# A change to a kernel

A Trainium2 kernel in raw Bass. Each change is traced through the code before it is run; then its result is given, and at the end why.

## The inputs

From the reference program:

~~~python
kernel_name = 'mk_perceiver_d1_seqx_r2_0a805f'
~~~

The reference program's inputs, by name, type and shape:

~~~text
x: float32 [64, 32, 512]
ctx_768: float32 [64, 257, 384]
L0_xattn_w_q: float32 [512, 1024]
L0_xattn_w_k: float32 [384, 1024]
L0_xattn_w_v: float32 [384, 1024]
L0_xattn_w_o: float32 [1024, 512]
L0_xattn_b_o: float32 [512]
L0_attn_w_attn: float32 [512, 1536]
L0_attn_w_proj: float32 [512, 512]
L0_attn_decay_raw: float32 [16]
L0_ffn_w1: float32 [512, 2048]
L0_ffn_b1: float32 [2048]
L0_ffn_w2: float32 [2048, 512]
L0_ffn_b2: float32 [512]
~~~

## The kernel

This version passes the check below. Parts that the changes do not touch are left out, as marked.

~~~python
from contextlib import ExitStack
import concourse.bass as bass
from concourse import mybir
F32 = mybir.dt.float32
F32R = mybir.dt.float32r
F16 = mybir.dt.float16
BF16 = mybir.dt.bfloat16
ALU = mybir.AluOpType
ACT = mybir.ActivationFunctionType
AX = mybir.AxisListType.X
P = 128
BANK = 512
QUAD = 32
HI, LO = 0, 1
# ... lines 15 to 17 left out
B, T, C = 64, 32, 512
S, CC = 257, 384
HX, DX = 16, 64
HS, DS = 16, 32
F = 2048
ROWS = B * T
INNER = HX * DX
DMA = 16
class Room:
# ... lines 27 to 32 left out
    def sb(self, name, shape, dt=F32, side=None):
        return self.stack.enter_context(self.nc.sbuf_tensor(f"{self.name}_{name}", shape, dt, side=side))
    def ring(self, name, n, shape, dt=F32):
        return [self.sb(f"{name}{i}", shape, dt) for i in range(n)]
    def banks(self, name, n):
        t = self.stack.enter_context(
            self.nc.psum_tensor(f"{self.name}_bank_{name}", [P, n, BANK], F32))
        return [t[:, i, :] for i in range(n)]
    def sems(self, *names):
        made = [self.nc.alloc_semaphore(name=f"{self.name}_{n}") for n in names]
        self.used += made
        return made
    def sem_ring(self, name, n):
        return self.sems(*[f"{name}{i}" for i in range(n)])
def f32(ap):
# ... lines 48 to 53 stand in the diff
        made = e.matmul(out, lhsT, rhs, start=n == 0, stop=n == last)
    return made
# ... lines 56 to 61 left out
class Scaled:
    def __init__(self, room, ident, ident_ready, banks, moments, z=(), parts=None, side=None, first=()):
        self.ident, self.ident_ready, self.banks, self.moments = ident, ident_ready, banks, moments
        self.first = first
        tiles = moments.shape[1]
        self.parts = parts or [(0, tiles)]
        self.safe, self.std, self.inv, self.corr, self.minus = (
            room.sb(f"ln_{n}", [P, tiles], side=side)[:] for n in ("safe", "std", "inv", "corr", "minus"))
        self.z, self.place = z, None
        self.steps, self.rooted, self.chain, self.turned, self.hi, self.lo = room.sems(
            "ln_steps", "ln_rooted", "ln_chain", "ln_turned", "ln_hi", "ln_lo")
    def part(self, j):
        return slice(*self.parts[j])
    def home(self, i):
        if i < len(self.first):
            return self.first[i][1]
        return self.place(i) if self.place else self.z[i % len(self.z)]
    def bank(self, i):
        return self.first[i][0] if i < len(self.first) else self.banks[i % len(self.banks)]
    def last_in_bank(self, i):
        if i < len(self.first):
            return None
        if i < len(self.first) + len(self.banks):
            return i % len(self.banks) if self.first else None
        return i - len(self.banks)
    def guard(self, e, j=0):
        at = self.part(j)
        e.tensor_scalar(self.safe[:, at], self.moments[:, at, 1], EPS, None, ALU.add).then_inc(self.steps, 1)
    def finish(self, e, j=0):
        at, n = self.part(j), 7 * j
        safe, inv, corr = self.safe[:, at], self.inv[:, at], self.corr[:, at]
# ... lines 93 to 97 left out
        e.tensor_tensor(corr, corr, safe, ALU.mult).then_inc(self.steps, 1)
        e.wait_ge(self.steps, n + 4)
        e.tensor_scalar(corr, corr, -0.5, 1.5, ALU.mult, ALU.add).then_inc(self.steps, 1)
        e.tensor_scalar(self.minus[:, at], self.moments[:, at, 0], -1.0, None, ALU.mult).then_inc(self.steps, 1)
        e.wait_ge(self.steps, n + 5)
        e.tensor_tensor(inv, inv, corr, ALU.mult).then_inc(self.steps, 1)
    def prepare(self, e, j=0):
        self.guard(e, j)
        self.finish(e, j)
# ... lines 107 to 119 stand in the diff
        if i == 0:
            e.wait_ge(self.ident_ready, 2)
        e.wait_ge(self.chain, i + 1)
        if self.last_in_bank(i) is not None:
            e.wait_ge(self.lo, self.last_in_bank(i) + 1)
# ... lines 125 to 130 stand in the diff
        e.activation(zt[:, HI, :, row:row + P], bank, ACT.Copy).then_inc(self.hi, 1)
    def low(self, e, i, zt, row):
        bank = self.bank(i).rearrange("p (k r) -> p k r", k=C // P)
        e.wait_ge(self.hi, i + 1)
        e.tensor_tensor(zt[:, LO, :, row:row + P], bank, f32(zt[:, HI, :, row:row + P]),
                        ALU.subtract).then_inc(self.lo, 1)
class FirstRows:
    def __init__(self, nc, stack, ident, ident_ready, moments):
        room = stack.enter_context(Room(nc, "p4a"))
        self.group, self.early = 256, 4
# ... lines 141 to 146 left out
            self.zt_next = later.enter_context(nc.sbuf_tensor("p5_zt", [P, 2, C // P, C], F32R))
        self.xs = room.ring("x", 3, [P, C])
        self.x_in = room.sem_ring("x_in", 3)
        self.queried, = room.sems("queried")
        self.norm = Scaled(room, ident, ident_ready, [], moments, z=[room.sb("z", [P, C])[:]],
                           parts=[(0, self.early), (self.early, ROWS // P)])
    def place(self, i):
        tiles = self.group // P
        return self.zts[i // tiles % 2], i % tiles * P
    def project_slice(self, e, wattn, bank, zt, s, first):
        for side in range(2):
            cols = first + (2 * (s % 2) + side) * P
# ... lines 159 to 164 left out
        room = stack.enter_context(Room(nc, "p5a"))
        self.early = 4
        self.w1 = room.sb("w1", [P, 2, C // P, C], F32R, side="right")
        self.zt = room.sb("zt", [P, 2, C // P, self.early * P], F32R, side="right")
        self.norm = Scaled(room, ident, ident_ready, [], moments, parts=[(0, self.early), (self.early, ROWS // P)],
                           side="right")
        self.w_in, = room.sems("w_in")
        self.late_in = room.sem_ring("late_in", 3)
def cross_attention(nc, kept, stack, ident, ident_ready, x_rows, w_q, w_k, w_v, w_o, b_o, ctx_dram, q_dram, o_dram,
                    x1_dram, moments, w_attn, w_proj, w_1, w_2, ffn_dram):
    G = 512
    NR, NQ, KT, NM = G // P, ROWS // G, C // P, INNER // P
    GB = 8
    GR = GB * T
# ... lines 179 to 182 left out
    NT = HX // HT
    NG = B // GB
# ... lines 185 to 187 left out
    KO, NX = INNER // P, GR // P
    EARLY = 6
    with Room(nc, "p2") as room:
        def carve(within, name, shape, dt=F32):
            return within.enter_context(nc.sbuf_tensor(f"p2_{name}", shape, dt))
        with ExitStack() as first:
            wq = carve(first, "wq", [P, 2, KT, INNER], F32R)
            zts = [carve(first, f"zt{i}", [P, 2, KT, G], F32R) for i in range(2)]
            xs = [carve(first, f"x{i}", [P, C])[:] for i in range(4)]
# ... lines 197 to 200 left out
        wattn = carve(kept, "wattn", [P, 2, KT, 3 * C], F32R)
        with ExitStack() as later:
            w2_at_proj = [carve(later, f"w2_at_proj{i}", [P, 2, C], F32R) for i in range(4)]
        wproj = carve(stack, "wproj", [P, 2, KT, C], F32R)
        ahead = FirstRows(nc, stack, ident, ident_ready, moments)
        ahead.w2 = w2_at_proj
# ... lines 207 to 225 left out
        w_raw = [carve(third, f"w_raw{i}", [P, C]) for i in range(4)]
# ... lines 227 to 240 left out
        NQB = len(quads)
# ... lines 242 to 255 left out
        with ExitStack() as later:
            later.enter_context(nc.psum_tensor("p2_bank_first", [P, BANK], F32))
            at_mix = later.enter_context(nc.psum_tensor("p4_bank_mm", [P, 3, BANK], F32))
        ahead.mm = [at_mix[:, i, :] for i in range(3)]
# ... lines 260 to 284 left out
        norm = Scaled(room, ident, ident_ready, b_score[0:2], x_moments, z=z,
                      parts=[(0, NR // 2), (NR // 2, NR), *((g * NR, (g + 1) * NR) for g in range(1, NQ))],
                      first=[(b_score[0], z[0]), (b_score[1], z[1]), (b_probt, z[2]),
                             (b_turn, blocks_in[:].rearrange("p i k c -> p (i k c)")[:, 0:C])])
        ahead.norm.banks = [b_turn]
# ... lines 290 to 297 left out
        odd_got, shifted, turned, ctxt_hi, ctxt_lo, ctx_hi, ctx_lo = room.sems(
# ... lines 299 to 305 left out
        w_in, o_got, x1_got, x1_gone = (room.sem_ring(n, k) for n, k in (
# ... lines 307 to 309 left out
        ffn_in, ffn_hi, ffn_lo, ffn_out = room.sems("ffn_in", "ffn_hi", "ffn_lo", "ffn_out")
        boundary, steps = [], []
# ... lines 312 to 359 left out
            return wo_early[:, :, k, :] if k < EARLY else wo_late[:, :, k - EARLY, :]
# ... lines 361 to 367 stand in the diff
        def last_user(k):
            users = [i for i in range(k) if buffer(i) == buffer(k)]
# ... lines 370 to 377 stand in the diff
            return [j] if 1 <= b % GB <= PER_GROUP and j < len(ffn_blocks) else []
        def later(g):
            return range(KO + g * KT, KO + (g + 1) * KT) if g < 4 else ()
        AHEAD = range(ahead.early)
# ... lines 382 to 386 left out
        def load_block(e, k):
# ... lines 388 to 391 left out
            rows = P // len(blocks[k][0])
# ... lines 393 to 426 left out
        def scaled_at(g, m):
            return [(g + 1) * NR + m - 2] if g + 1 < NQ and 0 <= m - 2 < NR else []
        def turned_at(g, m):
            if g == 0:
                return [NR + 2 * (m - 4), NR + 2 * (m - 4) + 1] if m in (4, 5) else []
            return [(g + 1) * NR + m - 3] if g + 1 < NQ and 0 <= m - 3 < NR else []
        def sync(e):
            def load_x(i):
                if i >= 4:
                    e.wait_ge(norm.chain, i - 3)
                e.dma_start(xs[i % 4], x_rows[i * P:(i + 1) * P, :]).then_inc(x_in[i % 4], DMA)
            def load_query_weights(k):
                e.dma_start(raw[k], w_q[k * P:(k + 1) * P, :]).then_inc(raw_in[k], DMA)
            def store_query(n, g, m):
                rows, cols = slice(m * P, (m + 1) * P), slice(g * G, (g + 1) * G)
# ... lines 442 to 445 left out
            def load_blocks(b):
                if b >= 1:
                    e.wait_ge(turned, KC * b)
                for q in range(NQD):
                    e.dma_start(blocks_in[q * QUAD:(q + 1) * QUAD, :, :, :].rearrange("p i j c -> p i (j c)"),
                                ctx_dram[b, 0:KEYS, q * KC * QUAD:(q + 1) * KC * QUAD].rearrange(
                                    "(i p) n -> p i n", p=QUAD)).then_inc(blocks_got, DMA)
# ... lines 453 to 461 left out
            def load_queries(g, t):
                tile, cols = quads[t % NQB], slice(g * GR, (g + 1) * GR)
# ... lines 464 to 472 left out
                for s in range(2):
                    e.dma_start(f32(tile[:, s]), q_dram[s, 2 * t * P:2 * (t + 1) * P, cols].rearrange(
                        "(u p) r -> p u r", p=P)).then_inc(q_got[t % NQB], DMA)
            def load_ffn_block(j):
                if j % PER_GROUP == 0:
# ... lines 478 to 484 stand in the diff
                e.wait_ge(ffn_lo, j + 1)
                e.dma_start(ffn_dram[j, LO], w_raw[0][:]).then_inc(ffn_out, DMA)
# ... lines 487 to 585 left out
        def gpsimd(e):
# ... lines 587 to 592 left out
            def split_query(g, t):
                n = g * NT + t
                hi, lo = (qo[:, s, 1, :, 4 * t:4 * t + 3:2, :].rearrange("p b h t -> p h b t") for s in (HI, LO))
# ... lines 596 to 613 left out
            def scale(b, tile):
                n = b * NT + tile
                e.wait_ge(inverted, n + 1)
# ... lines 617 to 623 stand in the diff
            make_identity(e, ident, ident_ready)
            e.memset(f32(none[:]), 0.0).then_inc(none_set, 1)
            for i in range(NR // 2):
                norm.scale(e, i, xs[i])
            e.wait_ge(norm.chain, NR)
# ... lines 629 to 656 left out
            for n in range(NG * NX):
                e.wait_ge(x1_got[n % 3], DMA * (n // 3 + 1))
                e.tensor_tensor(x1s[n % 3][:], x1s[n % 3][:], bias[:], ALU.add).then_inc(biased, 1)
# ... lines 660 to 666 stand in the diff
                if n >= 4:
                    e.wait_ge(lowered, n - 3)
                accumulate(e, b_out[n % 4], [t for k in range(KT) for t in three(
                    lambda h, k=k: wq[:, h, k, m * P:(m + 1) * P],
                    lambda h, k=k: zt[:, h, k, :])]).then_inc(projected, 1)
            def project_first():
                for k in range(KT):
# ... lines 674 to 720 left out
            def turn_probs(b, half):
                bank = probs_bank(b, half)
# ... lines 723 to 734 left out
            def mix(b, m):
                i, cols = b % 2, slice(m * P, (m + 1) * P)
# ... lines 737 to 746 left out
            def add_values(g, t, i, side, ks, bank):
                h, cols = 4 * t + 2 * i + side, slice(side * GR, (side + 1) * GR)
                for k in ks:
                    if h == 0:
                        e.wait_ge(out_lo, KC * (g * GB + GB - 1) + k + 1)
                    both, high = wv[:, k, h, :, :].rearrange("p s d -> p (s d)"), wv[:, k, h, HI, :]
# ... lines 753 to 776 left out
            def project_queries(g, t, j):
                tile = quads[t % NQB]
                top, low = slice(0, DX), slice(DX, P)
                e.wait_ge(q_got[t % NQB], 2 * DMA * (g * len(range(t % NQB, NT, NQB)) + t // NQB + 1))
                for m in range(KC):
                    cols = slice(m * P, (m + 1) * P)
# ... lines 783 to 785 left out
                    for i in range(2):
                        part = slice(i * GR, (i + 1) * GR)
                        for n, (a, b) in enumerate(((HI, HI), (HI, LO), (LO, HI))):
                            first = e.matmul(even[:, part], wk[top, a, 2 * t + i, cols], tile[top, b, i, :],
# ... lines 790 to 1036 left out
        def vector(e):
# ... lines 1038 to 1149 left out
            for g in range(NG + 1):
# ... lines 1151 to 1162 left out
                for b in range(g * GB, (g + 1) * GB):
                    first, second, last = b == g * GB, b == g * GB + 1, b == (g + 1) * GB - 1
# ... lines 1165 to 1230 left out
        with nc.Block() as block:
            block.tensor(tensor)
            block.scalar(scalar)
            block.vector(vector)
# ... lines 1235 to 1241 stand in the diff
    NB = P // T
    HG = P // DS
    NM = HS // HG
    SCALE = 1.0 / float(DS) ** 0.5
    parts = [slice(j * QUAD, (j + 1) * QUAD) for j in range(NB)]
    GF = 512
    NRF, NG, KF = GF // P, ROWS // GF, F // P
    NF = NG * KF
    SETS = 4
    LAG = 4
# ... lines 1252 to 1257 left out
    with Room(nc, "p4") as room:
        def over(within, name, shape, dt=F32):
            return within.enter_context(nc.sbuf_tensor(f"p5_{name}", shape, dt))
        zts, xs, x_in, norm = ahead.zts, ahead.xs, ahead.x_in, ahead.norm
        ys = room.ring("y", 3, [P, C])
        w_raw = room.sb("w_raw", [P, C])
# ... lines 1264 to 1277 left out
        with ExitStack() as later:
            xs_next = [over(later, f"x{i}", [P, C]) for i in range(4)]
# ... lines 1280 to 1298 left out
        blocks = room.stack.enter_context(nc.psum_tensor("p4_bank_blocks", [P, NB, NM, HG, T], F32))
# ... lines 1300 to 1306 left out
        plus, minus, last, base, quarter = (fixed_values[:, i:i + 1] for i in range(5))
        y_in, y_out = (room.sem_ring(n, 3) for n in ("y_in", "y_out"))
        counted, decay_in, made, logged = room.sems("counted", "decay_in", "mask_made", "mask_logged")
        queried = ahead.queried
        q_hi, q_lo, keyed, k_hi, k_lo = room.sems("q_hi", "q_lo", "keyed", "k_hi", "k_lo")
        valued, v_hi, v_lo = room.sems("valued", "v_hi", "v_lo")
        scored, masked, topped, less, exped, summed, inverted, normal, flipped = room.sems(
            "scored", "masked", "topped", "less", "exped", "summed", "inverted", "normal", "flipped")
        p_hi, p_lo, mixed, y_cut, y_hi, y_lo = room.sems("p_hi", "p_lo", "mixed", "y_cut", "y_hi", "y_lo")
# ... lines 1316 to 1321 stand in the diff
        gelu0, gelu1, sloped, scaled, joined, fixed = room.sems(
            "gelu0", "gelu1", "sloped", "scaled", "joined", "fixed")
        h_hi, h_lo, downed, out_cut, out_round, out_done = room.sems(
# ... lines 1325 to 1327 left out
        def next_row(t):
            return [t - NEXT] if 0 <= t - NEXT < after.early else []
# ... lines 1330 to 1348 left out
        def bank_is_free(e, kind, n):
            at = use_at[kind, n]
            if at >= 3:
                was, k = uses[at - 3]
                e.wait_ge(copied[was], k + 1)
        rows = [("x", i) for i in range(NT - after.early)]
        for i in range(after.early):
            rows += [("x", NT - after.early + i), ("n", i)]
        row_at = {row: n for n, row in enumerate(rows)}
        def row_is_in(e, kind, i):
            at = row_at[kind, i]
            e.wait_ge(x_in[at % 3], DMA * (at // 3 + 1))
# ... lines 1361 to 1371 stand in the diff
            k = n - LAG
            if k >= KF and k % KF == 0:
                return []
            return [k - 1, k] if k > KF and k % KF == 1 else [k] if k >= 0 else []
        def spans(n):
            return [(slice(0, GF), n + 1)] if n < NF - 1 else [
# ... lines 1378 to 1381 left out
        LAST_DOWNS = [(k, i) for rows in ((0, 1), (2,), (3,)) for k in (NF - 2, NF - 1) for i in rows]
        def row_is_down(i):
            if i < NT - NRF:
                return NRF * KF * (i // NRF) + NRF * (KF - 1) + i % NRF + 1
            return NRF * (NF - 2) + LAST_DOWNS.index((NF - 1, i % NRF)) + 1
# ... lines 1387 to 1393 stand in the diff
        def x_is_in(e, kind, i):
# ... lines 1395 to 1401 stand in the diff
                if at >= 3:
                    was, k = rows[at - 3]
                    e.wait_ge(norm.chain if was == "x" else after.norm.chain, k + 1)
                if kind == "n":
# ... lines 1406 to 1411 stand in the diff
                    e.wait_ge(y_seen, 2 * (i - 2))
                e.dma_start(ys[i % 3][:], x1_dram[i * P:(i + 1) * P, :]).then_inc(y_in[i % 3], DMA)
            def load_block(k):
                if k in (0, 1, 2, 3):
                    e.wait_ge(scored, NB * NT)
                elif k in (4, 5, 6, 12):
                    e.wait_ge(mixed, NB * (NT - 1))
                elif k in (7, 13):
                    e.wait_ge(mixed, NB * NT)
# ... lines 1421 to 1424 left out
                e.dma_start(f32(w2[k][:]), ffn_dram[F // C * KT + k].rearrange("s p c -> p s c")).then_inc(
                    w2_in[k % WIDE], DMA)
# ... lines 1427 to 1437 stand in the diff
                    e.wait_ge(out_done, count)
                    e.dma_start(out_rows[i * P:(i + 1) * P, at], x_of("y", i)[:, at]).then_inc(out_gone[i % NRF], DMA)
            e.dma_start(dec[:], decay_raw[None, :].to_broadcast([P, HS])).then_inc(decay_in, DMA)
            for i in range(ahead.early, ahead.early + 3):
                load_row("x", i)
            for i in range(3):
# ... lines 1444 to 1452 stand in the diff
                    e.wait_ge(norm.steps, 14)
                    e.dma_start(b1[:], b_1.rearrange("(f p) -> p f", p=P),
# ... lines 1455 to 1460 stand in the diff
                        e.wait_ge(valued, NT)
                        e.wait_ge(keyed, NT)
                    for k in range(KT):
                        e.dma_start(f32(wattn[:, :, k, (c - 1) * C:c * C]), ffn_dram[c * KT + k].rearrange(
                            "s p c -> p s c")).then_inc(after.late_in[c - 1], DMA)
                e.wait_ge(added, t + 1)
                e.dma_start(x2_dram[t * P:(t + 1) * P, :], ys[t % 3][:]).then_inc(y_out[t % 3], DMA)
# ... lines 1468 to 1472 left out
                load_block(k)
# ... lines 1474 to 1491 stand in the diff
        def gpsimd(e):
            def scale_next(i):
                source = row_is_in(e, "n", i)
                if i == 0:
                    e.wait_ge(made, 7)
                else:
                    e.wait_ge(after.norm.turned, i)
# ... lines 1499 to 1522 left out
            for t in range(NT):
# ... lines 1524 to 1537 left out
                if t == SEEN:
                    e.wait_ge(norm.steps, 14)
                    e.memset(plus, MAGIC).then_inc(consts, 1)
                    e.memset(minus, -MAGIC).then_inc(consts, 1)
                    e.memset(last, LAST).then_inc(consts, 1)
                    e.memset(base, -SNAP - LAST).then_inc(consts, 1)
                    e.memset(quarter, STEP - SNAP - LAST).then_inc(consts, 1)
            rest_by_slope(0)
# ... lines 1546 to 1551 stand in the diff
                if kind == "q" and s % 2 == 0:
                    e.wait_ge(norm.lo, NR * (g + 1))
                bank_is_free(e, kind, s)
                ahead.project_slice(e, wattn, bank, zt, s, first).then_inc(done, 1)
            def project_values(n):
                rows = slice(n % NR * P, (n % NR + 1) * P)
# ... lines 1558 to 1561 left out
            def scores(t):
                g, rows = t // NR, slice(t % NR * P, (t % NR + 1) * P)
# ... lines 1564 to 1578 left out
            def mix(t):
# ... lines 1580 to 1584 left out
                for m in range(NM):
                    for n, (a, b) in enumerate(((HI, HI), (HI, LO), (LO, HI))):
                        for j, part in enumerate(parts):
                            made = e.matmul(blocks[:, j, m], vs[t % 4][part, a, m * P:(m + 1) * P],
# ... lines 1589 to 1591 left out
            def project(t):
                bank_is_free(e, "p", t)
# ... lines 1594 to 1602 stand in the diff
                if f == 0:
                    e.wait_ge(after.norm.lo, NRF * (g + 1))
                if n == 0:
                    e.wait_ge(after.w_in, KT * DMA)
                if g == 0 and f > 0 and f % KT == 0:
                    e.wait_ge(after.late_in[f // KT - 1], KT * DMA)
# ... lines 1609 to 1612 left out
            def down(n, rows=range(NRF)):
# ... lines 1614 to 1618 left out
                for i in rows:
                    e.wait_ge(h_lo, spans(n)[-1 if i >= NRF // 2 else 0][1])
                    if f == 0 and g > 0:
                        e.wait_ge(out_cut, (g - 1) * NRF + i + 1)
                    for j, (lhsT, rhs) in enumerate(three(
                            lambda s: ht[n % SETS][:, s, i * P:(i + 1) * P], lambda s: w2[f][:, s, :])):
                        made = e.matmul(b_down[i], lhsT, rhs, start=f == 0 and j == 0, stop=f == KF - 1 and j == 2)
                    made.then_inc(downed, 1)
            for s in range(2):
                project_slice("k", s, C, keyed)
            project_values(0)
# ... lines 1630 to 1637 stand in the diff
                if t == NT - 2:
                    project(t - 2)
                if t == NT - 1:
# ... lines 1641 to 1648 stand in the diff
                    project(t - 2)
                if t + 2 < NT:
# ... lines 1651 to 1658 left out
            for n in range(AHEAD, NF + LAG):
                if n < NF:
                    up(n)
# ... lines 1662 to 1675 stand in the diff
                norm.high(e, i, *ahead.place(i))
            def high_slice(kind, s, tiles, seen, done):
                half = slice(2 * (s % 2), 2 * (s % 2) + 2)
                if s // 2 >= 2:
                    e.wait_ge(scored, NB * NR * (s // 2 - 1))
                e.wait_ge(seen, s + 1)
                e.activation(tiles[s // 2 % 2][:, HI, half, :].rearrange("p m r -> p (m r)"),
                             bank_of(kind, s), ACT.Copy).then_inc(done, 1)
# ... lines 1684 to 1750 left out
            high_values(1)
# ... lines 1752 to 1759 stand in the diff
                if t == SEEN:
# ... lines 1761 to 1766 stand in the diff
                if t + 4 < NT:
# ... lines 1768 to 1777 left out
            ends(1)
# ... lines 1779 to 1791 stand in the diff
                        rounded_sum(done * NRF + i)
                ends(n)
                high_h(n - 1)
            distance(NF - 2)
            ends(NF - 2)
            distance(NF - 1)
# ... lines 1798 to 1803 left out
        def vector(e):
            def low_slice(kind, s, tiles, seen, done):
                half = slice(2 * (s % 2), 2 * (s % 2) + 2)
                hi, lo = (tiles[s // 2 % 2][:, h, half, :].rearrange("p m r -> p (m r)") for h in (HI, LO))
# ... lines 1808 to 1852 left out
            def low_h(k, part=slice(None)):
                for at, count in spans(k)[part]:
                    e.wait_ge(h_hi, count)
# ... lines 1856 to 1864 stand in the diff
                    e.wait_ge(out_done, i - 1)
                if i == 0:
                    e.wait_ge(b2_in, DMA)
                for at, _ in out_spans(i):
                    e.tensor_tensor(sums[i % 2][:, at], b_down[i % NRF][:, at], b2[:, at], ALU.add).then_inc(out_cut, 1)
# ... lines 1870 to 1904 left out
            for t in range(NT):
# ... lines 1906 to 1912 left out
                e.wait_ge(scored, NB * (t + 1))
                for j, part in enumerate(parts):
                    e.scalar_tensor_tensor(
                        out=s[part].rearrange("p h m k -> p (h m) k"),
                        in0=blocks[part, :, :, j, :].rearrange("p h m k -> p (h m) k"),
                        scalar=SCALE, in1=mask[part].rearrange("p h m k -> p (h m) k"),
                        op0=ALU.mult, op1=ALU.add).then_inc(masked, 1)
                e.wait_ge(masked, NB * (t + 1))
# ... lines 1921 to 1928 stand in the diff
                    sums_of(t - 2)
# ... lines 1930 to 1932 left out
                e.wait_ge(exped, t + 1)
# ... lines 1934 to 1939 stand in the diff
                    round_up(0)
                if t >= 2:
# ... lines 1942 to 1948 stand in the diff
            snap(1)
            round_up(2)
# ... lines 1951 to 1954 left out
            for n in range(2, NF - 2):
                g = n // KF
                if n >= LAG:
# ... lines 1958 to 1960 left out
                if n == 3:
# ... lines 1962 to 1968 stand in the diff
                        output(done * NRF + i)
                        down_sum(done * NRF + i + 2)
# ... lines 1971 to 1980 stand in the diff
                    for i in range(2):
                        down_sum(done * NRF + i)
            round_up(NF - 2)
            low_h(NF - 4)
            snap(NF - 2)
            round_up(NF - 1)
# ... lines 1987 to 2008 left out
def build(nc, x, ctx_768, L0_xattn_w_q, L0_xattn_w_k, L0_xattn_w_v, L0_xattn_w_o, L0_xattn_b_o,
          L0_attn_w_attn, L0_attn_w_proj, L0_attn_decay_raw, L0_ffn_w1, L0_ffn_b1, L0_ffn_w2,
# ... lines 2011 to 2013 left out
    q_dram = nc.dram_tensor("q", [2, INNER, ROWS], F32, kind="Internal").ap()
# ... lines 2015 to 2020 stand in the diff
            b1 = later.enter_context(nc.sbuf_tensor("p5_b1", [P, F // P], F32))
            fixed_values = later.enter_context(nc.sbuf_tensor("p5_fixed", [P, 5], F32))
        x1_moments, x2_moments = (kept.enter_context(nc.sbuf_tensor(
            n, [P, ROWS // P, 2], F32)) for n in ("x1_moments", "x2_moments"))
        ident = kept.enter_context(nc.sbuf_tensor("ident", [P, P], F32))
        ident_ready = nc.alloc_semaphore(name="ident_ready")
        with ExitStack() as weights:
            wattn, wproj, ahead, x1_gone, ended = cross_attention(
# ... lines 2029 to 2035 stand in the diff
        "L0_ffn_b1", "L0_ffn_w2", "L0_ffn_b2"]
_OUTS = [((B, T, C), "float32")]
def kernel(**inputs):
# ... lines 2039 to 2053 left out
    got = tuple(r.results[0][f"out_{i}_dram"] for i in range(len(_OUTS)))
    return got[0]
~~~

## The check

Each version is built for the chip and then run in the instruction-level simulator with its race detector on. The run must end, and the outputs must be finite and agree with the reference within bounds. A version can fail by a data race, a semaphore race, a deadlock, NaN or inf, wrong values, a read of memory that it has not written, or a refusal by the build. The simulator fills memory that was never written with NaN and refuses most reads of bytes that still belong to an earlier tile.

## Change 1, to the kernel above

~~~diff
--- before.py
+++ after.py
@@ -48,6 +48,8 @@
     return ap.bitcast(F32)
 def three(a, b):
     return [(a(HI), b(HI)), (a(HI), b(LO)), (a(LO), b(HI))]
+def spread_rows(w, k):
+    return [w[b * P + k * QUAD:b * P + (k + 1) * QUAD] for b in range(P // QUAD)]
 def accumulate(e, out, terms):
     last = len(terms) - 1
     for n, (lhsT, rhs) in enumerate(terms):
@@ -107,13 +109,17 @@
     def root(self, e, j=0):
         e.wait_ge(self.steps, 7 * j + 1)
         e.activation(self.std[:, self.part(j)], self.safe[:, self.part(j)], ACT.Sqrt).then_inc(self.rooted, 1)
-    def scale(self, e, i, x):
+    def scale(self, e, i, x, spread=False):
         for j, (first, _) in enumerate(self.parts):
             if i == first:
                 e.wait_ge(self.steps, 7 * (j + 1))
         if not self.place and i >= max(len(self.z), len(self.first)):
             e.wait_ge(self.turned, i - len(self.z) + 1)
-        e.tensor_scalar(self.home(i), x, self.minus[:, i:i + 1], self.inv[:, i:i + 1],
+        z = self.home(i)
+        if spread:
+            z = z.rearrange("p (k b j) -> p b k j", k=C // P, j=QUAD)
+            x = x.rearrange("p (b k j) -> p b k j", k=C // P, j=QUAD)
+        e.tensor_scalar(z, x, self.minus[:, i:i + 1], self.inv[:, i:i + 1],
                         ALU.add, ALU.mult).then_inc(self.chain, 1)
     def turn(self, e, i):
         bank, z = self.bank(i), self.home(i)
@@ -125,6 +131,12 @@
         for k in range(C // P):
             made = e.transpose(bank[:, k * P:(k + 1) * P], z[:, k * P:(k + 1) * P], self.ident[:])
         made.then_inc(self.turned, 1)
+    def turn_blocks(self, e, i):
+        bank, z = self.bank(i), self.home(i)
+        if self.last_in_bank(i) is not None:
+            e.wait_ge(self.lo, self.last_in_bank(i) + 1)
+        e.transpose(bank.rearrange("p (k a r) -> p a k r", k=C // P, r=QUAD),
+                    z.rearrange("p (a k j) -> p a k j", k=C // P, j=QUAD)).then_inc(self.turned, 1)
     def high(self, e, i, zt, row):
         bank = self.bank(i).rearrange("p (k r) -> p k r", k=C // P)
         e.wait_ge(self.turned, i + 1)
@@ -361,7 +373,7 @@
         blocks = [([head_rows(k // 2 * 4 + k % 2 + i) for i in (0, 2)], wo(k)) for k in range(KO)]
         for c in range(3):
             cols = slice(c * C, (c + 1) * C)
-            blocks += [([w_attn[k * P:(k + 1) * P, cols]], wattn[:, :, k, cols]) for k in range(KT)]
+            blocks += [([w[:, cols] for w in spread_rows(w_attn, k)], wattn[:, :, k, cols]) for k in range(KT)]
         blocks += [([w_proj[k * P:(k + 1) * P, :]], wproj[:, :, k, :]) for k in range(KT)]
         def buffer(k):
             return k % 2 if k < EARLY else (k - EARLY + 2) % 4
@@ -370,8 +382,10 @@
             return users[-1] if users else None
         def pieces(k):
             return sum(len(blocks[i][0]) for i in range(k + 1) if buffer(i) == buffer(k))
-        ffn_blocks = [w_1[k * P:(k + 1) * P, c * C:(c + 1) * C] for c in range(F // C) for k in range(KT)]
-        ffn_blocks += [w_2[k * P:(k + 1) * P, :] for k in range(F // P)]
+        ffn_blocks = [[w[:, c * C:(c + 1) * C] for w in spread_rows(w_1, k)] for c in range(F // C) for k in range(KT)]
+        ffn_blocks += [[w_2[k * P:(k + 1) * P, :]] for k in range(F // P)]
+        def pieces_of_ffn(j):
+            return sum(len(ffn_blocks[i]) for i in range(j + 1))
         PER_GROUP = 5
         def ffn_block_of(b):
             j = b // GB * PER_GROUP + b % GB - 1
@@ -478,7 +492,9 @@
                     e.wait_ge(queried, UNITS * NT * (j // PER_GROUP + 1))
                 else:
                     e.wait_ge(ffn_out, 2 * DMA * j)
-                e.dma_start(w_raw[0][:], ffn_blocks[j]).then_inc(ffn_in, DMA)
+                rows = P // len(ffn_blocks[j])
+                for i, source in enumerate(ffn_blocks[j]):
+                    e.dma_start(w_raw[0][i * rows:(i + 1) * rows, :], source).then_inc(ffn_in, DMA)
             def store_ffn_block(j):
                 e.wait_ge(ffn_hi, j + 1)
                 e.dma_start(ffn_dram[j, HI], w_raw[1][:]).then_inc(ffn_out, DMA)
@@ -617,7 +633,7 @@
                 e.tensor_scalar(probs[n % 6][:, 0:KEYS], probs[n % 6][:, 0:KEYS], small[n % 4][:, 2:3], 1.0,
                                 ALU.mult, ALU.mult).then_inc(normal, 1)
             def split_ffn_block(j):
-                e.wait_ge(ffn_in, DMA * (j + 1))
+                e.wait_ge(ffn_in, DMA * pieces_of_ffn(j))
                 e.tensor_copy(w_raw[1][:].bitcast(F32R), w_raw[0][:]).then_inc(ffn_hi, 1)
                 e.wait_ge(ffn_hi, j + 1)
                 e.tensor_tensor(w_raw[0][:].bitcast(F32R), w_raw[0][:], w_raw[1][:], ALU.subtract).then_inc(ffn_lo, 1)
@@ -660,7 +676,7 @@
                 if n in scaled_at_tile:
                     i = scaled_at_tile[n]
                     e.wait_ge(ahead.x_in[i % 3], DMA * (i // 3 + 1))
-                    ahead.norm.scale(e, i, ahead.xs[i % 3][:])
+                    ahead.norm.scale(e, i, ahead.xs[i % 3][:], spread=True)
         def tensor(e):
             def project(g, m):
                 n, zt = g * NM + m, zts[g % 2]
@@ -1235,7 +1251,7 @@
             block.gpsimd(gpsimd)
             block.sync(sync)
         return wattn, wproj, ahead, x1_gone, [s for s in room.used if s not in x1_gone]
-def last_stages(nc, ahead, after, x1_dram, x1_gone, wattn, wproj, decay_raw, ffn_dram, x2_dram, x2_moments,
+def last_stages(nc, ahead, after, x1_dram, x1_gone, wattn, wproj, decay_raw, ffn_dram, x2_dram, x2_moments, z_dram,
                 b_1, b1, fixed_values, b_2, out_rows, ended):
     G = ahead.group
     NR, NT, KT = G // P, ROWS // P, C // P
@@ -1316,6 +1332,8 @@
         projected, added, y_seen = room.sems("projected", "added", "y_seen")
         nc.clear_and_free_semaphores(ended)
         b1_in, b2_in, consts = room.sems("b1_in", "b2_in", "consts")
+        x_put, n_put, x_blocks, z_in = room.sems("x_put", "n_put", "x_blocks", "z_in")
+        n_blocks = room.sem_ring("n_blocks", 2)
         w2_in, next_in, out_gone = (room.sem_ring(n, k) for n, k in (("w2_in", WIDE), ("next_in", 4), ("out_gone", 4)))
         upped, rounded, absed, left, snapped, apart = room.sems(
             "upped", "rounded", "absed", "left", "snapped", "apart")
@@ -1361,11 +1379,15 @@
             return xs[at % 3][:]
         def first_weights(s, k, f):
             return after.w1[:, s, k, f * P:(f + 1) * P] if f < KT else wattn[:, s, k, (f - KT) * P:(f - KT + 1) * P]
-        def tile_at(n, first):
+        LOADED, ROOTED = 1, 4
+        def row_at_step(n, steps):
             g, f = divmod(n, KF)
-            return [(g + 1) * NRF + (f - first) // 2] if n < NF and g + 1 < NG and f >= first and (
-                f - first) % 2 == 0 and (f - first) // 2 < NRF else []
-        LOADED, SCALED, TURNED = 4, 5, 7
+            return [(g + 1) * NRF + i for i in range(NRF) if n < NF and g + 1 < NG and steps(g)[i] == f]
+        def scaled_at(n):
+            return row_at_step(n, lambda g: (6, 7, 8, 9) if g == 0 else (3, 5, 7, 9))
+        def turned_at(n):
+            return row_at_step(n, lambda g: (9, 10, 11, 13) if g == 0 else (7, 9, 11, 13))
+        homes = [*(x[:] for x in xs), norm.z[0]]
         def done_at(n):
             return [(n - LAG) // KF] if n >= LAG and (n - LAG) % KF == KF - 1 else []
         def downs_at(n):
@@ -1387,7 +1409,6 @@
         x_uses = []
         for n in range(NF + LAG):
             x_uses += [("y", done * NRF + i) for done in done_at(n) for i in range(NRF)]
-            x_uses += [("z", i) for i in tile_at(n, LOADED)]
         x_at = {use: n for n, use in enumerate(x_uses)}
         def x_of(kind, i):
             return xs_next[x_at[kind, i] % len(xs_next)][:]
@@ -1395,7 +1416,7 @@
             at = x_at[kind, i]
             e.wait_ge(next_in[at % len(xs_next)], DMA * (at // len(xs_next) + 1))
         norm.banks = after.norm.banks = turn_bank
-        after.norm.place = lambda i: w_raw[:] if i < after.early else x_of("z", i)
+        after.norm.place = lambda i: w_raw[:] if i < after.early else homes[i % 4]
         def sync(e):
             def load_row(kind, i):
                 at = row_at[kind, i]
@@ -1406,6 +1427,24 @@
                     e.wait_ge(y_out[i % 3], DMA * (i // 3 + 1))
                 source = (x1_dram if kind == "x" else x2_dram)[i * P:(i + 1) * P, :]
                 e.dma_start(xs[at % 3][:], source).then_inc(x_in[at % 3], DMA)
+            def put_row(kind, i):
+                scaled, done, at = (norm, x_put, 0) if kind == "x" else (after.norm, n_put, 1)
+                e.wait_ge(scaled.chain, i + 1)
+                e.dma_start(z_dram[at, i], scaled.home(i)).then_inc(done, DMA)
+            def load_blocks(kind, i):
+                if kind == "x":
+                    e.wait_ge(x_put, DMA * (i - ahead.early + 1))
+                else:
+                    e.wait_ge(n_put, DMA * (i + 1))
+                    if i >= 2:
+                        e.wait_ge(after.norm.turned, i - 1)
+                home, source, got = (norm.home(i), z_dram[0, i], x_blocks) if kind == "x" else (
+                    after.norm.home(i), z_dram[1, i], n_blocks[i % 2])
+                for b in range(NB):
+                    e.dma_start(home[b * QUAD:(b + 1) * QUAD, :].rearrange("r (a n) -> r a n", n=P),
+                                source[:, b * P:(b + 1) * P].rearrange("(a r) n -> r a n", r=QUAD)).then_inc(got, DMA)
+            def load_next(i):
+                e.dma_start(homes[i % 4], x2_dram[i * P:(i + 1) * P, :]).then_inc(z_in, DMA)
             def load_y(i):
                 if i >= 3:
                     e.wait_ge(y_out[i % 3], DMA * (i // 3))
@@ -1427,11 +1466,8 @@
             def load_x(n):
                 kind, i = x_uses[n]
                 if n >= len(xs_next):
-                    was, j = x_uses[n - len(xs_next)]
-                    if was == "z":
-                        e.wait_ge(after.norm.turned, j + 1)
-                    else:
-                        e.wait_ge(out_gone[j % NRF], DMA * (j // NRF + 1))
+                    j = x_uses[n - len(xs_next)][1]
+                    e.wait_ge(out_gone[j % NRF], DMA * (j // NRF + 1))
                 e.dma_start(x_of(kind, i), x2_dram[i * P:(i + 1) * P, :]).then_inc(next_in[n % len(xs_next)], DMA)
             def store(i):
                 for at, count in out_spans(i):
@@ -1444,9 +1480,16 @@
                 e.wait_ge(x1_gone[i], DMA * len(range(i, NT, 3)))
             for i in range(3):
                 load_y(i)
+            put_row("x", ahead.early)
+            load_blocks("x", ahead.early)
             for k in range(KT):
                 e.dma_start(f32(after.w1[:, :, k, :]), ffn_dram[k].rearrange("s p c -> p s c")).then_inc(after.w_in, DMA)
+            put_row("x", ahead.early + 1)
+            load_blocks("x", ahead.early + 1)
             for t in range(NT):
+                blocked = [("n", i) for i in next_row(t + 1)] + ([("x", t + 6)] if t + 6 < NT else [])
+                for row in blocked:
+                    put_row(*row)
                 if t + 7 < NT:
                     load_row("x", t + 7)
                 if t == 0:
@@ -1455,6 +1498,8 @@
                                 allow_slow_non_contiguous=True).then_inc(b1_in, DMA)
                 for i in next_row(t + 3):
                     load_row("n", i)
+                for row in blocked:
+                    load_blocks(*row)
                 if t in LATE_IN:
                     c = LATE_IN[t]
                     if c == 1:
@@ -1474,18 +1519,25 @@
             e.dma_start(b2[:], b_2[None, :].to_broadcast([P, C])).then_inc(b2_in, DMA)
             for i in range(3):
                 e.wait_ge(y_out[i], DMA * len(range(i, NT, 3)))
+            e.wait_ge(after.norm.chain, after.early)
+            e.wait_ge(norm.turned, NT)
             at = 0
             for n in range(LOADED, NF + LAG):
+                if n < NF - KF and n % KF == LOADED:
+                    for i in range(NRF):
+                        if n >= KF:
+                            e.wait_ge(after.norm.turned, n // KF * NRF + i + 1)
+                        load_next((n // KF + 1) * NRF + i)
                 for done in done_at(n):
                     for i in range(NRF):
                         load_x(at)
                         at += 1
                     for i in range(NRF):
                         store(done * NRF + i)
-                for i in tile_at(n, LOADED):
-                    load_x(at)
-                    at += 1
-                if n + 7 < KF:
+                for i in scaled_at(n - 1):
+                    put_row("n", i)
+                    load_blocks("n", i)
+                if 11 <= n + 7 < KF:
                     load_block(n + 7)
             for i in range(NRF):
                 e.wait_ge(out_gone[i], DMA * (NG - 1 + len(out_spans(NT - NRF + i))))
@@ -1546,6 +1598,9 @@
             low_mix(NT - 1)
             for n in range(1, NF):
                 rest_by_slope(n)
+                for i in scaled_at(n):
+                    e.wait_ge(z_in, DMA * NRF * (i // NRF))
+                    after.norm.scale(e, i, homes[i % 4])
         def tensor(e):
             def project_slice(kind, s, first, done):
                 g, zt, bank = s // 2, zts[s // 2 % 2], bank_of(kind, s)
@@ -1594,9 +1649,6 @@
                 e.wait_ge(y_lo, t + 1)
                 accumulate(e, bank_of("p", t), [x for k in range(KT) for x in three(
                     lambda h, k=k: yt[t % 2][:, h, k, :], lambda h, k=k: wproj[:, h, k, :])]).then_inc(projected, 1)
-            def turn_next(i):
-                e.wait_ge(norm.lo, NT - after.early + i + 1)
-                after.norm.turn(e, i)
             def up(n):
                 g, f = divmod(n, KF)
                 zt = zts_next[g % 2]
@@ -1630,8 +1682,6 @@
             project_values(1)
             for t in range(NT):
                 scores(t)
-                for i in next_row(t - 1):
-                    turn_next(i)
                 if t + 2 < NT:
                     project_slice("q", t + 2, 0, queried)
                     project_slice("k", t + 2, C, keyed)
@@ -1641,8 +1691,6 @@
                     up(1)
                 if t:
                     mix(t - 1)
-                if t + 4 < NT:
-                    norm_turn(e, t + 4)
                 if t == NT - 2:
                     up(0)
                 elif t >= 2:
@@ -1662,14 +1710,8 @@
                 for k in downs_at(n):
                     if k < NF - 2:
                         down(k)
-                for i in tile_at(n, TURNED):
-                    after.norm.turn(e, i)
             for k, i in LAST_DOWNS:
                 down(k, (i,))
-        def norm_turn(e, i):
-            if i > NT - after.early:
-                e.wait_ge(after.norm.lo, i - (NT - after.early))
-            norm.turn(e, i)
         def scalar(e):
             def high_rows(i):
                 e.wait_ge(valued, NR * (i // NR - 1))
@@ -1752,8 +1794,6 @@
             for t in range(NT):
                 if 1 <= t and t + 1 < NT:
                     high_values(t + 1)
-                for i in next_row(t - 1):
-                    after.norm.high(e, i, after.zt, i * P)
                 if t + 2 < NT:
                     high_slice("q", t + 2, qts, queried, q_hi)
                 exponent(t)
@@ -1761,6 +1801,8 @@
                     after.norm.root(e, 0)
                 if t + 2 < NT:
                     high_slice("k", t + 2, kts, keyed, k_hi)
+                for i in next_row(t - 1):
+                    after.norm.high(e, i, after.zt, i * P)
                 if t:
                     cut_mix(t - 1)
                 high_probs(t)
@@ -1779,13 +1821,13 @@
             high_h(0)
             for n in range(2, NF - 2):
                 g = n // KF
-                if n == SCALED - 1:
+                if n == ROOTED:
                     after.norm.root(e, 1)
                 for done in done_at(n):
                     for i in range(2):
                         rounded_sum(done * NRF + i)
                 distance(n)
-                for i in tile_at(n, TURNED):
+                for i in turned_at(n):
                     after.norm.high(e, i, zts_next[(g + 1) % 2], i % NRF * P)
                 for done in done_at(n):
                     for i in range(2, NRF):
@@ -1856,9 +1898,6 @@
                     e.scalar_tensor_tensor(out=ht[k % SETS][:, LO, at], in0=m_[k % SETS][:, at], scalar=MAGIC,
                                            in1=f32(ht[k % SETS][:, HI, at]), op0=ALU.subtract,
                                            op1=ALU.subtract).then_inc(h_lo, 1)
-            def scaled_rows(i):
-                x_is_in(e, "z", i)
-                after.norm.scale(e, i, x_of("z", i))
             def down_sum(i):
                 e.wait_ge(downed, row_is_down(i))
                 if i >= 2:
@@ -1921,8 +1960,6 @@
                 e.tensor_reduce(st[:, 0, :], by_head, AX, ALU.max).then_inc(topped, 1)
                 if 1 <= t and t + 1 < NT:
                     low_values(t + 1)
-                for i in next_row(t - 1):
-                    after.norm.low(e, i, after.zt, i * P)
                 if t + 2 < NT:
                     low_slice("q", t + 2, qts, q_hi, q_lo)
                 if t == NT - 2:
@@ -1934,6 +1971,10 @@
                 e.tensor_reduce(st[:, 1, :], by_head, AX, ALU.add).then_inc(summed, 1)
                 e.wait_ge(summed, t + 1)
                 e.reciprocal(st[:, 2, :], st[:, 1, :]).then_inc(inverted, 1)
+                for i in next_row(t - 1):
+                    e.wait_ge(n_blocks[i % 2], NB * DMA * (i // 2 + 1))
+                    e.wait_ge(norm.lo, NT - after.early + i + 1)
+                    after.norm.turn_blocks(e, i)
                 if t + 2 < NT:
                     low_slice("k", t + 2, kts, k_hi, k_lo)
                 if t == NT - 2:
@@ -1942,7 +1983,13 @@
                     e.wait_ge(p_lo, t - 1)
                 e.wait_ge(normal, t + 1)
                 e.transpose(flat[t % 2][:].rearrange("p h m q -> p (h m) q"), by_head).then_inc(flipped, 1)
+                for i in next_row(t - 1):
+                    after.norm.low(e, i, after.zt, i * P)
                 if t + 4 < NT:
+                    e.wait_ge(x_blocks, NB * DMA * (t + 1))
+                    if t + 4 >= NT - after.early + 1:
+                        e.wait_ge(after.norm.lo, t + 4 - (NT - after.early))
+                    norm.turn_blocks(e, t + 4)
                     norm.low(e, t + 4, *ahead.place(t + 4))
                 if 2 <= t and t != NT - 2:
                     sums_of(t - 2)
@@ -1962,7 +2009,7 @@
                     sums_of(NT - 1)
                     e.wait_ge(y_seen, 2 * NT)
                     after.norm.guard(e, 1)
-                if n == SCALED:
+                if n == ROOTED + 1:
                     after.norm.finish(e, 1)
                 for done in done_at(n):
                     for i in range(2):
@@ -1971,10 +2018,11 @@
                 for done in done_at(n - 1):
                     for i in range(2, NRF):
                         output(done * NRF + i)
-                for i in tile_at(n, SCALED):
-                    scaled_rows(i)
+                for i in turned_at(n):
+                    e.wait_ge(n_blocks[i % 2], NB * DMA * (i // 2 + 1))
+                    after.norm.turn_blocks(e, i)
                 snap(n)
-                for i in tile_at(n, TURNED):
+                for i in turned_at(n):
                     after.norm.low(e, i, zts_next[(g + 1) % 2], i % NRF * P)
                 join(n - 1)
                 for done in done_at(n + 1):
@@ -2015,6 +2063,7 @@
     o_dram = nc.dram_tensor("o", [INNER, ROWS], F32, kind="Internal").ap()
     x1_dram = nc.dram_tensor("x1", [ROWS, C], F32, kind="Internal").ap()
     x2_dram = nc.dram_tensor("x2", [ROWS, C], F32, kind="Internal").ap()
+    z_dram = nc.dram_tensor("z", [2, ROWS // P, P, C], F32, kind="Internal").ap()
     ffn_dram = nc.dram_tensor("ffn", [2 * F // P, 2, P, C], F32, kind="Internal").ap()
     with ExitStack() as kept:
         with ExitStack() as later:
@@ -2029,7 +2078,7 @@
                 nc, kept, weights, ident, ident_ready, x_rows, L0_xattn_w_q, L0_xattn_w_k, L0_xattn_w_v, L0_xattn_w_o, L0_xattn_b_o,
                 ctx_768, q_dram, o_dram, x1_dram, x1_moments, L0_attn_w_attn, L0_attn_w_proj, L0_ffn_w1, L0_ffn_w2, ffn_dram)
             after = FirstProducts(nc, kept, ident, ident_ready, x2_moments)
-            last_stages(nc, ahead, after, x1_dram, x1_gone, wattn, wproj, L0_attn_decay_raw, ffn_dram, x2_dram, x2_moments,
+            last_stages(nc, ahead, after, x1_dram, x1_gone, wattn, wproj, L0_attn_decay_raw, ffn_dram, x2_dram, x2_moments, z_dram,
                         L0_ffn_b1, b1, fixed_values, L0_ffn_b2, out_rows, ended)
 _INS = ["x", "ctx_768", "L0_xattn_w_q", "L0_xattn_w_k", "L0_xattn_w_v", "L0_xattn_w_o",
         "L0_xattn_b_o", "L0_attn_w_attn", "L0_attn_w_proj", "L0_attn_decay_raw", "L0_ffn_w1",
~~~

### Trace

1. Hunks in order.
- `spread_rows` is new: four 32-row slices of a weight.
- `scale(spread=)` permutes the z columns.
- `turn_blocks` is a Vector 32x32 block transpose into the turn bank.
- `blocks` for w_attn and `ffn_blocks` for w_1 become four pieces each. `pieces_of_ffn` gives the count for `ffn_in`.
- The early rows in cross attention are scaled with `spread=True`.
- `z_dram` [2,16,128,512] is added, with semaphores `x_put, n_put, x_blocks, z_in, n_blocks[2]`.
- `scaled_at`/`turned_at` replace `tile_at`. `homes` is three `xs` plus `norm.z[0]`.
- "z" leaves `x_uses`.
- Sync gains `put_row`, `load_blocks`, `load_next`. gpsimd scales FFN rows.
- The tensor engine loses `turn_next`, `norm_turn` and the FFN turns. Scalar `high` moves. Vector gains the turns.

2. Do the channel layouts agree? `spread_rows` puts weight row b*128+k*32+j on partition b*32+j of tile k. With `spread=True`, z column k*128+b*32+j holds x column b*128+k*32+j. The TensorE transpose of tile k then puts channel b*128+k*32+j on partition b*32+j. The early rows match.

3. For later rows, `load_blocks` gives home[b*32+r, a*128+n] = z[a*32+r, b*128+n]. `turn_blocks` reads column a*128+k*32+j and writes column k*128+a*32+r, swapping r and j inside a block. The result is bank[b*32+j, k*128+a*32+r] = z[a*32+r, b*128+k*32+j], the weight's order with row a*32+r. `wproj` and w_2 keep plain order, and their other operands are not z. w_1 is spread, and both `after.early` rows and later rows go through `load_blocks`. The values agree.

4. Operands: the transpose is fp32 SBUF to fp32 PSUM, in 32x32 blocks on all partitions, and a Vector write of 4-byte data to PSUM is allowed. Its patterns have three free dims, against two in `transpose(flat...)`. The Trainium skill gives a 4-D operand layout and does not rule this out for the transpose; whether the builder takes it is not printed. The added DMAs move contiguous runs of at least 512 bytes and take partitions from dim 0.

5. Piece counts: load j of a w_1 FFN block issues four DMAs into w_raw[0] at 32-row steps. `split_ffn_block` waits DMA*pieces_of_ffn(j): 64 at j=0, 128 at j=1, 1024 at j=15, 1040 at j=16. Within a group, load j first waits `ffn_out` 2*DMA*j, so counts cannot mix. Attention blocks use `rows = P // len(blocks[k][0])` and `pieces`, already general.

6. Attention x rows pass through one buffer, z[0]. Scale of row i waits `turned` >= i. The put waits `chain` i+1, and the load waits `x_put` DMA*(i-3). First: row 4 gives x_put 16, then four loads give x_blocks 64, and Vector at t=0 waits 64*1. Row 5 can only be scaled after row 4 is turned, so its loads never fill row 4's count. Last: row 15 at t=11 waits 64*12, matching 12 rows.

7. Is there a cycle between sync and Vector? Sync at t puts row t+6, needing row t+5 turned, which is Vector at t+1. Its blocks were issued in sync t-1. Sync t-1 ends on `added` >= t, met by `sums_of(t-1)` at Vector t+1. Vector t+2 then waits on row t+6 from sync t. The chain moves forward. Before the loop, row 5 needs only Vector t=0, whose row 4 is already loaded.

8. Next rows: row 13's wait on `after.norm.lo` >= 1 lands at t=9. There, n0 must be turned by t=9, so NEXT <= 8; n0's own wait `norm.lo` >= 13 needs row 12, at t=8, so NEXT >= 8. Taking NEXT = 8: sync puts n0 at t=7, Vector turns it at t=9, and n3 is turned at t=12. Sync t=7+i needs n(i-1) turned at Vector 8+i, whose blocks come from sync 6+i. Its turn stands before Vector's `normal` wait, so a gpsimd `scale_next` ahead of normalising does not block it. The x turn stands after that wait. The place of the x scale on gpsimd is left out, so no cycle is shown there.

9. `load_row` slots: x14 waits n0's chain and x15 waits n1's chain, each already waited by a put in that same t. n1 waits x12 and n3 waits x14, likewise already put. `LATE_IN` keys are left out; its c=1 wait is safe if it stands after t=10, where n3's blocks are issued.

10. PSUM turn bank: Vector writes, Scalar reads after `turned`, and Vector reads after `hi`. The next write waits `lo` through `last_in_bank`, and switches between the two norms carry `norm.lo` and `after.norm.lo` waits. Row 13 waits 1, and n0 waits 13. The removed `chain` wait is replaced by the block semaphores, which follow the put that waited for chain. The ident wait is not needed by a Vector transpose.

11. FFN rows: KF=16, NF=64. At n=1 rows 4-7 go to the homes after `norm.turned` 16, which implies all x scales are done; chain of `after.norm` at 4 covers the n rows read from xs. Scales at n=6..9 wait z_in 64, and puts follow at n=7..10. Loads of row 6 wait turned 5 (Vector n=9), and row 7 waits 6 (n=10). Turns are at 9, 10, 11, 13. Middle: load_next row 8 at n=17 waits turned 5. Scales are at 19, 21, 23, 25, and sync n=19's stores finish by Vector n=20 or 21, before the turn at 23. Last: row 15 is scaled at 41 and turned at 45, inside `range(2, NF - 2)`.

12. `n_blocks[i%2]`: row i's load waits row i-2 turned, so 64*(i//2+1) is exact. n_put is DMA*(i+1), and load order equals put order. Rows in z_dram are distinct. x2 rows were waited through `y_out`. Finish at n=5 precedes the steps 14 wait at n=6.

13. w2 blocks: `11 <= n+7 < KF` is still n=4..8. `load_x` now has only y uses, and its reuse waits on `out_gone` of the earlier row in the same buffer.

14. Do `homes` share bytes with an FFN tile? `zt_next` is carved under `later` just before `xs` in FirstRows, and where `zts` lies (lines 141-146) is left out. If `zt_next` covers xs and z, row 4's `high` would overwrite homes of rows 5-7. The printed lines do not show that overlap.

15. Weighing: layouts, counts and reuse waits close. The riskiest new access is Vector's read of z[0] after the in-place block load, closed by `e.wait_ge(x_blocks, NB * DMA * (t + 1))`. What stays open is the unseen placement of `zt_next` and the gpsimd order. The forecast is a pass, with overlap in the homes as the main residual risk.

Verdict before the run: it passes the check (chance of passing: 70 in 100).

### Result

The version read memory that it had not written, or went out of bounds.

~~~text
RuntimeError: Attempt to read data for sbuf tensor p5_zt (id: 43) accessed memory that's potentially conflicting with
  - p4a_x1 (line 34, 
~~~

## Trying a fix

Step 14 left this overlap open. The message sets a read of `p5_zt`, the tile `zt_next`, against `p4a_x1`, `xs[1]` of `FirstRows`; its list is cut there. `homes` must leave those bytes and share `xs_next` with the y rows under ordered waits.

~~~diff
--- before.py
+++ after.py
@@ -1380,13 +1380,13 @@
         def first_weights(s, k, f):
             return after.w1[:, s, k, f * P:(f + 1) * P] if f < KT else wattn[:, s, k, (f - KT) * P:(f - KT + 1) * P]
-        LOADED, ROOTED = 1, 4
+        LOADED, ROOTED = 4, 4
         def row_at_step(n, steps):
             g, f = divmod(n, KF)
             return [(g + 1) * NRF + i for i in range(NRF) if n < NF and g + 1 < NG and steps(g)[i] == f]
         def scaled_at(n):
-            return row_at_step(n, lambda g: (6, 7, 8, 9) if g == 0 else (3, 5, 7, 9))
+            return row_at_step(n, lambda g: (6, 7, 8, 9) if g == 0 else (5, 6, 7, 9))
         def turned_at(n):
-            return row_at_step(n, lambda g: (9, 10, 11, 13) if g == 0 else (7, 9, 11, 13))
-        homes = [*(x[:] for x in xs), norm.z[0]]
+            return row_at_step(n, lambda g: (9, 10, 11, 13) if g == 0 else (8, 9, 11, 13))
+        homes = [x[:] for x in xs_next]
         def done_at(n):
             return [(n - LAG) // KF] if n >= LAG and (n - LAG) % KF == KF - 1 else []
@@ -1466,4 +1466,6 @@
             def load_x(n):
                 kind, i = x_uses[n]
+                if i + NRF < NT:
+                    e.wait_ge(after.norm.turned, i + NRF + 1)
                 if n >= len(xs_next):
                     j = x_uses[n - len(xs_next)][1]
@@ -1522,4 +1524,5 @@
             e.wait_ge(after.norm.chain, after.early)
             e.wait_ge(norm.turned, NT)
+            e.wait_ge(y_seen, 2 * NT)
             at = 0
             for n in range(LOADED, NF + LAG):
@@ -1528,4 +1531,5 @@
                         if n >= KF:
                             e.wait_ge(after.norm.turned, n // KF * NRF + i + 1)
+                            e.wait_ge(out_gone[i], DMA * (n // KF))
                         load_next((n // KF + 1) * NRF + i)
                 for done in done_at(n):
~~~

The homes leave the bytes of `zt_next`. In `xs_next`, y row i waits until row i+4 is turned, and the next load waits for `out_gone` and the earlier turn. Loads at n=4, 20 and 36 precede scales at 6, 21 and 37. The added `y_seen` wait needs only Vector up to n=3. Risks are tiles of attention under `xs_next` with waits in left-out lines, and the gpsimd order; neither looks likely to fail. Chance of passing: 77 in 100.

The patched version passed the check.

The run confirms that the rows of the FFN can share `xs_next` with the y rows under the added waits; the patched version was not run on a chip. The patch cures the fault. It gives up the load at sync step 1 and the scales at offset 3 of the later groups. The waits on `after.norm.chain`, `norm.turned` and `y_seen` before the loop may be more order than needed; no run tested them alone.

## Why change 1 failed

In `FirstRows`, `self.zt_next = later.enter_context(...)` is carved in a temporary stack, and `self.xs = room.ring("x", 3, [P, C])` follows outside it, so the same space is handed out again: 16 KiB per partition for the one, 8 KiB for three x tiles and z. Before the change the x tiles were dead when `zt_next` came alive. The deciding rule is the simulator's ownership of bytes. A chip would be harmed too (not run): two live tensors overwrite each other.

The trace in hindsight. Step 14 asked the right question, "Do `homes` share bytes with an FFN tile?", but left it at "The printed lines do not show that overlap". The indentation is printed: `self.zt_next = later.enter_context(` stands deeper than `self.xs`, which comes right after it at the outer level. Reserving space in a stack that closes, then allocating over it, is the pattern also used for `w2_at_proj` before `wproj`. The lines that the change removed pointed the same way: their FFN rows used `xs_next`, to which the patched version returns.

Step 11 checked the homes only against their previous users, through `norm.turned` and `after.norm.chain`, and never against the tile that takes over their bytes. Step 15 said that the reuse waits close, which was false for the homes: no wait kept row 4's `high` into `zt_next` behind the last use of the homes of rows 5 to 7. It named the overlap as residual risk, yet forecast a pass.

To carry over. When a change keeps using an old buffer in a later phase, look for every tensor that may lie on its bytes, such as one carved in a temporary stack that closes before that buffer's allocation, and check that their lifetimes stay apart.
